# A change to a kernel

A Trainium2 kernel in raw Bass. Each change is traced through the code before it is run; then its result is given, and at the end why.

## The inputs

From the reference program:

~~~python
kernel_name = 'mk_conv_attn_hybrid_d4_conv_nchw512_r4_acbb0f'
~~~

The reference program's inputs, by name, type and shape:

~~~text
x: float32 [16, 128, 16, 16]
L0_conv_conv_w: float32 [32, 128, 1, 1]
L0_conv_conv_b: float32 [32]
L0_conv_conv_k_w: float32 [1, 2, 1, 1]
L0_conv_conv_k_b: float32 [1]
L0_conv_conv_k2_w: float32 [1, 2, 1, 1]
L0_conv_conv_k2_b: float32 [1]
L0_conv_conv_kernel_w: float32 [25, 1, 1, 1]
L0_conv_conv_kernel_b: float32 [25]
L0_conv_conv_kernel2_w: float32 [9, 1, 1, 1]
L0_conv_conv_kernel2_b: float32 [9]
L0_conv_adap_bias: float32 [32]
L0_conv_atrous_bias: float32 [32]
L0_conv_fuse_w: float32 [128, 64, 1, 1]
L0_conv_fuse_b: float32 [128]
L2_attn_Wq: float32 [128, 128]
L2_attn_bq: float32 [128]
L2_attn_Wk: float32 [128, 128]
L2_attn_bk: float32 [128]
L2_attn_Wv: float32 [128, 128]
L2_attn_bv: float32 [128]
L2_attn_Wo: float32 [128, 128]
L2_attn_bo: float32 [128]
L2_ffn_router_w: float32 [8, 128]
L2_ffn_w_gate: float32 [8, 128, 256]
L2_ffn_w_up: float32 [8, 128, 256]
L2_ffn_w_down: float32 [8, 256, 128]
L3_attn_Wq: float32 [128, 128]
L3_attn_Wkv: float32 [256, 128]
L3_ffn_Wg: float32 [128, 8]
L3_ffn_W: float32 [8, 128, 512]
L3_ffn_V: float32 [8, 128, 512]
L3_ffn_W2: float32 [8, 512, 128]
~~~

## The kernel

This version passes the check below. Parts that the changes do not touch are left out, as marked.

~~~python
from contextlib import ExitStack
import concourse.bass as bass
from concourse import mybir
F32 = mybir.dt.float32
F32R = mybir.dt.float32r
U32 = mybir.dt.uint32
I32 = mybir.dt.int32
ALU = mybir.AluOpType
ACT = mybir.ActivationFunctionType
AX_X = mybir.AxisListType.X
P = 128
N, C, H, W = 16, 128, 16, 16
# ... lines 13 to 20 left out
FR, FC = 21, 20
# ... lines 22 to 35 left out
class Kit:
    used = []
    def __init__(self, nc, ctx):
        self.nc, self.ctx = nc, ctx
    def sb(self, name, shape, dt=F32):
        return self.ctx.enter_context(self.nc.sbuf_tensor(name, shape, dt))
    def sem(self, name):
        s = self.ctx.enter_context(self.nc.semaphore(name))
# ... lines 44 to 81 left out
def clear_semaphores(nc):
    numbers = sorted(s.num for s in Kit.used)
    assert numbers[-1] - numbers[0] + 1 == len(numbers)
    Kit.used.clear()
    with nc.Block() as block:
# ... lines 87 to 97 left out
def adaptive_conv(nc, top, x_dram, cw_dram, cb_dram, f1_dram, f2_dram, fuse_dram, ab_dram, fb_dram,
                  taps_dram, scal_dram):
    X, ps = top.X, top.ps
    with ExitStack() as ctx:
        k = Kit(nc, ctx)
        xn = top.T[:].rearrange("p t c -> p (t c)")
        cw = k.sb("cw", [P, P])
        cb = k.sb("cb", [P, 1])
        f1 = k.sb("f1", [P, P])
        f2 = k.sb("f2", [P, P])
        fuse = k.sb("fuse", [2 * CM, P])
        ab = k.sb("ab", [2 * CM, 1])
        fb = k.sb("fb", [P, 1])
        taps = k.sb("taps", [P, 4, TAP_TILES])
        scal = k.sb("scal", [P, 6])
        gavg = top.gavg
        stats = k.sb("stats", [P, N, 6])
        mean_c = k.sb("mean_c", [P, N])
        dev = k.sb("dev", [P, N])
        sq = k.sb("sq", [P, N])
        shift = k.sb("shift_a", [P, N])
        pooled = k.sb("pooled", [P, N])
        g = k.sb("g", [P, N])
        kimg = k.sb("kimg", [P, N, TAP_TILES])
        kdom = k.sb("kdom", [P, TAP_TILES])
        counts = k.sb("counts", [P, 2, TAP_TILES])
        gk = k.sb("gk", [P, 2, N, TAP_TILES])
        cbias = k.sb("cbias", [P, 1])
        wimg = k.sb("wimg", [P, 2, TAP_TILES, P])
        fcol = k.sb("fcol", [P, N, FR * FC])
        frow = k.sb("frow", [P, N, FR * FC])
        fcol_v = fcol[:].rearrange("p n (r c) -> p n r c", c=FC)
        frow_v = frow[:].rearrange("p n (r c) -> p n r c", c=FC)
        x_in = [k.sem(f"x_in{i}") for i in range(4)]
        w_in, taps_in = k.sem("w_in"), k.sem("taps_in")
        pool_chain, dve_chain = k.sem("pool_chain_a"), k.sem("dve_chain_a")
        consts_ready, pads_ready = k.sem("consts_ready"), k.sem("pads_ready")
        mean_ready, mean_ps, var_ready, var_ps = (k.sem(s) for s in ("mean_rd", "mean_ps", "var_rd", "var_ps"))
        std_ready, xn_ready = k.sem("std_ready"), k.sem("xn_ready")
        pooled_ready, g_ps, g_ready, bias_ps = (k.sem(s) for s in ("pooled_rd", "g_ps", "g_rd", "bias_ps"))
        feat_ps, feat_act, shift_ready = k.sem("feat_ps"), k.sem("feat_act"), k.sem("shift_rd")
        wimg_ready, wimg_used, out_read = (k.sem(s) for s in ("wimg_rd", "wimg_used", "out_read"))
        wimg_half, lone_ready, gk_ready = k.sem("wimg_half"), k.sem("lone_rd"), k.sem("gk_rd")
# ... lines 141 to 147 stand in the diff
                sp.dma_start(X[:, i * (TOK // 4):(i + 1) * (TOK // 4)],
                             x_dram[:, i * (TOK // 4):(i + 1) * (TOK // 4)]).then_inc(x_in[i], 16)
            for dst, src in ((cw, cw_dram), (cb, cb_dram), (f1, f1_dram), (f2, f2_dram), (fuse, fuse_dram),
                             (ab, ab_dram), (fb, fb_dram)):
                sp.dma_start(dst[:], src).then_inc(w_in, 16)
            sp.dma_start(taps[:], taps_dram).then_inc(taps_in, 16)
            sp.dma_start(scal[:], scal_dram.partition_broadcast(P)).then_inc(taps_in, 16)
        @block.gpsimd
        def _(pool):
            step = Chain(pool, pool_chain)
            step(nc.gpsimd.memset(top.ident[:], 1.0))
            step(nc.gpsimd.affine_select(out=top.ident[:], in_=top.ident[:], compare_op=ALU.is_equal, fill=0.0,
                                         base=0, pattern=[[-1, P]], channel_multiplier=1))
            step(nc.gpsimd.memset(gavg[:], 1.0 / GN_GROUP))
            gv = gavg[:].rearrange("p (g r) -> p g r", r=GN_GROUP)
            step(nc.gpsimd.affine_select(out=gv, in_=gv, compare_op=ALU.is_ge, fill=0.0, base=0,
                                         pattern=[[-GN_GROUP, P // GN_GROUP], [0, GN_GROUP]], channel_multiplier=1))
# ... lines 165 to 172 stand in the diff
            act.wait_ge(std_ready, 1)
            nc.scalar.activation(top.rstd[:], VAR, ACT.Sqrt, bias=top.eps5[:]).then_inc(std_ready, 1)
            act.wait_ge(shift_ready, 1)
            def normed(pair):
                for a in range(2):
                    n = 2 * pair + a
                    last = nc.scalar.activation(xn[:, bass.ds(n * PIX, PIX)], X[:, bass.ds(n * PIX, PIX)], ACT.Identity,
# ... lines 180 to 185 stand in the diff
                    rows = slice(q * CM, (q + 1) * CM)
                    for dst, r0, c0 in ((fcol_v, 3, 3 - q), (frow_v, 3 - q, 2)):
                        o = dst[rows, bass.ds(2 * pair, 2), r0:r0 + H, c0:c0 + W]
# ... lines 189 to 194 stand in the diff
                    for t in LONE:
                        last = nc.scalar.activation(wimg[:, a, t, :], f1[:], ACT.Copy,
                                                    scale=gk[:, 0, bass.ds(n, 1), t])
                    last.then_inc(lone_ready, 1)
# ... lines 199 to 206 stand in the diff
                    normed(2 * i + b + 2)
                    lone_taps(2 * i + b)
            for b in range(2):
                features(N // 2 - 2 + b, b)
                lone_taps(N // 2 - 2 + b)
        @block.tensor
        def _(pe):
            pe.wait_ge(mean_ready, 1)
            pe.wait_ge(consts_ready, 1)
            nc.tensor.matmul(MEAN, gavg[:], mean_c[:], start=True, stop=True).then_inc(mean_ps, 1)
            pe.wait_ge(var_ready, 1)
            nc.tensor.matmul(VAR, gavg[:], sq[:], start=True, stop=True).then_inc(var_ps, 1)
            pe.wait_ge(w_in, 7 * 16)
            pe.wait_ge(pooled_ready, 1)
            nc.tensor.matmul(G, cw[:], pooled[:], start=True, stop=True).then_inc(g_ps, 1)
            pe.wait_ge(g_ready, 1)
            nc.tensor.matmul(BIAS, fuse[:], ab[:], start=True, stop=True).then_inc(bias_ps, 1)
            def features(pair, b):
                pe.wait_ge(xn_ready, pair + 1)
                nc.tensor.matmul(ps[:, b, :], cw[:], xn[:, bass.ds(pair * 2 * PIX, 2 * PIX)],
                                 start=True, stop=True).then_inc(feat_ps, 1)
            def convolve(pair, b):
                for a in range(2):
                    pe.wait_ge(wimg_ready, 2 * pair + a + 1)
                    pe.wait_ge(lone_ready, 2 * pair + a + 1)
                    for t in range(TAP_TILES):
                        src, r0, c0 = (fcol_v, 1 + t, 1) if t < KS else (frow_v, 1 + t - KS, KS - 1)
                        rhs = src[:, bass.ds(2 * pair + a, 1), r0:r0 + H, c0:c0 + W]
                        last = nc.tensor.matmul(ps[:, 2 + b, a * PIX:(a + 1) * PIX], wimg[:, a, t, :],
                                                rhs.rearrange("p n r c -> p (n r) c"),
                                                start=(t == 0), stop=(t == TAP_TILES - 1))
                    last.then_inc(wimg_used, 1)
            for b in range(2):
                features(b, b)
            keep_warm(nc, top, 3, 7, xn)
            with pe.Fori(0, N // 4 - 1) as i:
                for b in range(2):
                    pair = 2 * i + b
                    pe.wait_ge(feat_act, pair + 1)
                    pe.wait_ge(out_read, pair + 1)
                    convolve(pair, b)
                    features(pair + 2, b)
            for b in range(2):
                pair = N // 2 - 2 + b
                pe.wait_ge(feat_act, pair + 1)
                pe.wait_ge(out_read, pair + 1)
                convolve(pair, b)
        @block.vector
        def _(dve):
# ... lines 256 to 291 left out
            for m in range(2):
# ... lines 293 to 302 left out
                nc.vector.scalar_tensor_tensor(gk[:, m, :, :], kimg[:], 0.0, each(counts[:, m, :]), ALU.max,
                                               ALU.mult).then_inc(gk_ready, 1)
                dve.wait_ge(gk_ready, m + 1)
            dve.wait_ge(bias_ps, 1)
            step(nc.vector.tensor_tensor(cbias[:], BIAS, fb[:], ALU.add))
            def stationary(pair, a):
                n = 2 * pair + a
# ... lines 310 to 317 left out
                last.then_inc(wimg_ready, 1)
            def outputs(pair, b):
                dve.wait_ge(wimg_used, 2 * pair + 4)
                at = X[:, bass.ds(pair * 2 * PIX, 2 * PIX)]
                nc.vector.scalar_tensor_tensor(at, ps[:, 2 + b, :], cbias[:], at, ALU.add,
                                               ALU.add).then_inc(out_read, 1)
                dve.wait_ge(out_read, pair + 3)
                for a in range(2):
                    n = 2 * pair + a
                    nc.vector.bn_stats(top.gn_stats[:, bass.ds(n, 1), :].rearrange("p a s -> p (a s)"),
                                       X[:, bass.ds(n * PIX, PIX)])
            dve.sem_inc(wimg_used, 2)
            dve.sem_inc(out_read, 2)
            for a in range(2):
                stationary(0, a)
            with dve.Fori(0, N // 4 - 1) as i:
                for b in range(2):
                    for a in range(2):
                        stationary(2 * i + b + 1, a)
                    outputs(2 * i + b, b)
            for a in range(2):
                stationary(N // 2 - 1, a)
            outputs(N // 2 - 2, 0)
            outputs(N // 2 - 1, 1)
def box_conv(nc, top, load_next):
    X, T, ps = top.X, top.T, top.ps
    PH, PW = H + 2, W + 2
    with ExitStack() as ctx:
        k = Kit(nc, ctx)
        mean_c = k.sb("mean_c2", [P, N])
        dev = k.sb("dev2", [P, N])
        sq = k.sb("sq2", [P, N])
        shift = k.sb("shift", [P, N])
        pad = k.sb("pad", [P, 4, PH * PW])
        rows = k.sb("rows", [P, 4, PH * W])
        mid = k.sb("mid", [P, 4, PIX])
        gavg = top.gavg
        dve_chain = k.sem("dve_chain_b")
        mean_ready, mean_ps, var_ready, var_ps, std_ready, norm_ready = (
            k.sem(s) for s in ("b_mean_rd", "b_mean_ps", "b_var_rd", "b_var_ps", "b_std_rd", "b_norm_rd"))
        pad_ready, rows_half, rows_ready, mid_ready, tok_ps, tok_ready = (
# ... lines 359 to 365 stand in the diff
        @block.scalar
        def _(act):
            act.wait_ge(var_ps, 1)
            nc.scalar.activation(top.rstd[:], VAR, ACT.Sqrt, bias=top.eps5[:]).then_inc(std_ready, 1)
            act.wait_ge(norm_ready, 1)
            act.sem_inc(tok_ready, 4)
            def normed(at, first, last):
                act.wait_ge(rows_ready, at.n + 1)
                inner = pad[:, at.b4, :].rearrange("p (r c) -> p r c", c=PW)[:, 1:1 + H, 1:1 + W]
                nc.scalar.activation(inner, image(at.n).rearrange("p (r c) -> p r c", c=W), ACT.Identity,
                                     bias=shift[:, bass.ds(at.n, 1)],
                                     scale=top.rstd[:, bass.ds(at.n, 1)]).then_inc(pad_ready, 1)
            def tokens(at, first, last):
                act.wait_ge(tok_ps, at.n + 5)
                nc.scalar.activation(T[:, bass.ds(2 * at.n, 2), :].rearrange("p t c -> p (t c)"),
                                     ps[:, at.b4, 0:2 * P], ACT.Copy).then_inc(tok_ready, 1)
            pipeline(act, [(-2, normed), (1, tokens)], N)
        @block.gpsimd
        def _(pool):
            nc.gpsimd.memset(pad[:], 0.0).then_inc(rows_ready, 4)
            def middle(at, first, last):
                pool.wait_ge(rows_ready, at.n + 5)
                pool.wait_ge(tok_ps, at.n + 1)
                nc.gpsimd.tensor_tensor(mid[:, at.b4, :], image(at.n), rows[:, at.b4, W:W + PIX],
                                        ALU.add).then_inc(mid_ready, 1)
            pipeline(pool, [(0, middle)], N)
        @block.tensor
        def _(pe):
            pe.wait_ge(mean_ready, 1)
            nc.tensor.matmul(MEAN, gavg[:], mean_c[:], start=True, stop=True).then_inc(mean_ps, 1)
            pe.wait_ge(var_ready, 1)
            nc.tensor.matmul(VAR, gavg[:], sq[:], start=True, stop=True).then_inc(var_ps, 1)
            pe.sem_inc(tok_ps, 4)
            def transpose(at, first, last):
                pe.wait_ge(mid_ready, at.n + 1)
                pe.wait_ge(tok_ready, at.n + 1)
                for half in range(2):
                    o = ps[:, at.b4, half * P:(half + 1) * P]
                    row = half * P
                    nc.tensor.matmul(o, rows[:, at.b4, row:row + P], top.ident[:], start=True, stop=False)
                    nc.tensor.matmul(o, rows[:, at.b4, row + 2 * W:row + 2 * W + P], top.ident[:], start=False,
# ... lines 407 to 484 left out
def softmax_attention(nc, top, weights):
# ... lines 486 to 490 left out
    with ExitStack() as ctx:
        k = Kit(nc, ctx)
        wq, wk, wv, wo = weights.wq, weights.wk, weights.wv, weights.wo
        bq, bk, bv, bo = weights.bq, weights.bk, weights.bv, weights.bo
        w_in = weights.loaded
        upper = k.sb("upper", [P, 1])
        lower = k.sb("lower", [P, 1])
        warm = k.sb("warm", [P, 1])
        one_row = k.sb("one_row", [P, 1])
        xn = k.sb("xn_c", [P, 2, 2, C])
        xT = k.sb("xT_c", [P, 2, PIX])
        q32 = k.sb("q32", [P, 2, 2, PIX])
        k32 = k.sb("k32", [P, 2, 2, PIX])
        q_low = k.sb("q_low", [P, 2, PIX], F32R)
        qa = k.sb("qa", [P, 2, 2, PIX], F32R)
        qb = k.sb("qb", [P, 2, 2, PIX], F32R)
        ka = k.sb("ka", [P, 2, 2, PIX], F32R)
        kl = k.sb("kl", [P, 2, PIX])
        kb = k.sb("kb", [P, 2, 2, PIX], F32R)
        negmax = k.sb("negmax", [P, 2, 2, P])
        vaug = k.sb("vaug", [P, 2, 2, NH, 32])
        prob = k.sb("prob", [P, NH, 2, PIX])
        heads_T = k.sb("heads_T", [P, 2, PIX])
        inv = k.sb("inv", [P, 2 * NH])
        heads = k.sb("heads", [P, 2, P])
        att = k.sb("att", [P, PIX])
        masks_ready, chain, chain2, zeros_ready, passed_pool = (
            k.sem(f"c_{s}") for s in ("masks", "chain", "chain2", "zeros", "passed_pool"))
        xn_ready, xT_ps, xT_ready, q_ps, k_ps, v_ps = (
            k.sem(f"c_{s}") for s in ("xn_rd", "xT_ps", "xT_rd", "q_ps", "k_ps", "v_ps"))
        q_ready, k_ready, q_low_ready, qa_ready, ka_ready, kl_ready, kb_ready, v_ready = (
            k.sem(f"c_{s}") for s in ("q_rd", "k_rd", "q_low_rd", "qa_rd", "ka_rd", "kl_rd", "kb_rd", "v_rd"))
        max_ps, max_ready, maxT_ps, qb_ready, score_ps, prob_ready = (
            k.sem(f"c_{s}") for s in ("max_ps", "max_rd", "maxT_ps", "qb_rd", "score_ps", "prob_rd"))
        pv_ps, headsT_ready, heads_ps, inv_ready, heads_ready, att_ps, att_ready, out_ps, bo_added, tok_ready = (
            k.sem(f"c_{s}") for s in ("pv_ps", "headsT_rd", "heads_ps", "inv_rd", "heads_rd", "att_ps", "att_rd",
                                      "out_ps", "bo_added", "tok_rd"))
        Q = ps[:, 4, :].rearrange("p (g t) -> p g t", g=2)
        MAXT = Q
        K = ps[:, 5, :].rearrange("p (g t) -> p g t", g=2)
        PV = ps[:, 6, :].rearrange("p (g t) -> p g t", g=2)
        HEADS = ps[:, 6, :].rearrange("p (t g c) -> p t g c", t=2, g=2)
        ATT = ps[:, 6, 0:PIX]
# ... lines 534 to 540 stand in the diff
                body(n, n % 2, n)
            with eng.Fori(0, (N - 6) // 2) as i:
                for c in (2, 3):
                    body(2 * i + c, c % 2, None)
            for n in range(N - 4, N):
                body(n, n % 2, n)
        def image_exists(known, ahead):
            return known is None or 0 <= known + ahead < N
        def images_up_to(n, known):
            return n if known is None else min(n, N)
        @block.gpsimd
        def _(pool):
            nc.gpsimd.memset(vaug[:, 1], 0.0).then_inc(chain2, 1)
            pool.wait_ge(chain2, 1)
            nc.gpsimd.memset(vaug[:, 1, :, :, 0:1], 1.0).then_inc(zeros_ready, 1)
            pool.wait_ge(masks_ready, 1)
            pool.wait_ge(w_in, 9 * 16)
            def splits(m, b, fresh=False):
                if not fresh or b == 1:
                    pool.wait_ge(qa_ready, m)
                wait_apart(pool, q_ready, m + 1, passed_pool)
                nc.gpsimd.tensor_scalar(q_low[:], q32[:, b], lower[:], None, ALU.mult).then_inc(q_low_ready, 1)
                pool.wait_ge(q_low_ready, m + 1)
                if not fresh:
                    pool.wait_ge(score_ps, NH * m - NH)
                nc.gpsimd.tensor_tensor(qa[:, b], q32[:, b], q_low[:], ALU.subtract).then_inc(qa_ready, 1)
                wait_apart(pool, k_ready, m + 1, passed_pool)
                nc.gpsimd.tensor_copy(ka[:, b], k32[:, b]).then_inc(ka_ready, 1)
                pool.wait_ge(ka_ready, m + 1)
                if not fresh or b == 1:
                    pool.wait_ge(kb_ready, m)
                nc.gpsimd.tensor_tensor(kl[:], k32[:, b], ka[:, b], ALU.subtract).then_inc(kl_ready, 1)
                wait_apart(pool, kl_ready, m + 1, passed_pool)
                nc.gpsimd.tensor_scalar(kb[:, b], kl[:], upper[:], one_row[:], ALU.mult,
                                        ALU.add).then_inc(kb_ready, 1)
                wait_apart(pool, xn_ready, m + 1, passed_pool)
                t = T[:, bass.ds(2 * m, 2), :]
                nc.gpsimd.tensor_tensor(t, t, bo[:], ALU.add).then_inc(bo_added, 1)
            splits(0, 0, True)
            splits(1, 1, True)
            def period(n, b, known):
# ... lines 582 to 923 left out
class WeightSplit:
    WIDTH = 512
    def __init__(self, nc, k, moe, w_in_dram):
        self.nc, self.moe, self.dram = nc, moe, w_in_dram
        self.per_expert = 2 * moe.F // self.WIDTH
        self.pieces = moe.E * self.per_expert
        self.raw = k.sb(f"{moe.tag}_raw", [P, 2, self.WIDTH])
        self.loaded = [k.sem(f"{moe.tag}_raw_in{b}") for b in range(2)]
        self.high_ready, self.low_ready = k.sem(f"{moe.tag}_w_high_rd"), k.sem(f"{moe.tag}_w_low_rd")
# ... lines 933 to 935 left out
    def load(self, sp, i):
        if i >= 2:
            sp.wait_ge(self.low_ready, i - 1)
# ... lines 939 to 946 left out
    def low(self, eng, vector, i):
        eng.wait_ge(self.high_ready, i + 1)
        vector.tensor_tensor(self.piece(self.moe.w_low, i), self.raw[:, i % 2, :], self.piece(self.moe.w_high, i),
                             ALU.subtract).then_inc(self.low_ready, 1)
def linear_attention(nc, top, wq_dram, wkv_dram, first):
    T, ps, ident = top.T, top.ps, top.ident
    NH, HD = 8, 16
    EPS = 1e-6
    ONES = 8
    AW = C + ONES
    with ExitStack() as ctx:
        k = Kit(nc, ctx)
        wq = k.sb("e_wq", [P, C])
        wkv = k.sb("e_wkv", [P, 2 * C])
        own = k.sb("e_own", [P, AW])
        yg = k.sb("e_yg", [P, 4, 2, 2, C])
        mean_var = k.sb("e_mean_var", [P, TILES, 2])
        log_var = k.sb("e_log_var", [P, TILES])
        rstd = k.sb("e_rstd", [P, TILES])
        shift = k.sb("e_shift", [P, TILES])
        xn = k.sb("e_xn", [P, 2, 2, C])
        xT = k.sb("e_xT", [P, 2, PIX])
        q_exp = k.sb("e_q_exp", [P, PIX])
        q_pos = k.sb("e_q_pos", [P, PIX])
        q = k.sb("e_q", [P, 2, PIX])
        k_exp = k.sb("e_k_exp", [P, 2, C])
        k_pos = k.sb("e_k_pos", [P, 2, C])
        kf = k.sb("e_k", [P, 2, 2, C])
        v = k.sb("e_v", [P, 2, 2, AW])
        kv = k.sb("e_kv", [P, 2, AW])
        inv = k.sb("e_inv", [P, 2, 2, NH])
        heads = k.sb("e_heads", [P, 2, 2, C])
        w_in, chain_pool, own_ready, ones_ready = (
            k.sem(f"e_{s}") for s in ("w_in", "chain_pool", "own_rd", "ones_rd"))
        gathered = [k.sem(f"e_gathered{b}") for b in range(4)]
        first_added, combined, stats_ready, var_ready, log_ready, rstd_ready, shift_ready = (
            k.sem(f"e_{s}") for s in ("first_added", "combined", "stats_rd", "var_rd", "log_rd", "rstd_rd", "shift_rd"))
        xn_ready, xT_ps, xT_ready, q_ps, kv_ps, q_parts, kv_parts, qf_ready, kf_ready = (
            k.sem(f"e_{s}") for s in ("xn_rd", "xT_ps", "xT_rd", "q_ps", "kv_ps", "q_parts", "kv_parts",
                                      "qf_rd", "kf_rd"))
        sum_ps, sum_ready, out_ps, inv_ready, heads_ready, tok_ready = (
            k.sem(f"e_{s}") for s in ("sum_ps", "sum_rd", "out_ps", "inv_rd", "heads_rd", "tok_rd"))
        XT = lambda b: ps[:, 4 * b, 0:PIX]
        Q = lambda b: ps[:, 4 * b, PIX:2 * PIX]
# ... lines 991 to 997 stand in the diff
            sp.dma_start(wkv[:], wkv_dram).then_inc(w_in, 16)
        @block.gpsimd
        def _(pool):
            step = Chain(pool, chain_pool)
            def gather(n):
                if n >= 4:
                    pool.wait_ge(combined, n - 3)
                for t in range(2):
                    for c in range(2):
                        tile = 2 * n + t
                        nc.gpsimd.indirect_dma_start(
                            yg[:, n % 4, t, c, :], None, first.y_dram,
                            bass.IndirectOffsetOnAxis(ap=first.slot[:, c, tile:tile + 1],
                                                      axis=0)).then_inc(gathered[n % 4], 16)
            def add_output(n):
                pool.wait_ge(heads_ready, n + 3)
                t = T[:, 2 * n:2 * n + 2, :]
                nc.gpsimd.tensor_tensor(t, t, heads[:, n % 2], ALU.add).then_inc(tok_ready, 1)
            gather(0)
            nc.gpsimd.memset(v[:, :, :, C:], 1.0).then_inc(ones_ready, 1)
            step(nc.gpsimd.memset(own[:], 1.0))
            gather(1)
            for cols, within in ((own[:, 0:C].rearrange("p (h d) -> p h d", d=HD), [[0, HD]]), (own[:, C:], [])):
                step(nc.gpsimd.affine_select(out=cols, in_=cols, compare_op=ALU.is_ge, fill=0.0, base=0,
                                             pattern=[[-HD, NH]] + within, channel_multiplier=1))
                step(nc.gpsimd.affine_select(out=cols, in_=cols, compare_op=ALU.is_ge, fill=0.0, base=HD - 1,
                                             pattern=[[HD, NH]] + within, channel_multiplier=-1))
            nc.gpsimd.memset(top.pool_scratch[:], 0.0).then_inc(own_ready, 1)
            pool.sem_inc(tok_ready, 2)
            gather(2)
            gather(3)
            for n in range(4, N + 8):
                if n < N:
                    gather(n)
                if n >= 8:
                    add_output(n - 8)
        @block.scalar
        def _(act):
            nc.scalar.preload_act_table_set("natural_log_exp_and_others")
            act.wait_ge(ones_ready, 1)
# ... lines 1038 to 1168 left out
def route(nc, top, moe, router_dram, w_out_dram, split=None):
# ... lines 1170 to 1182 left out
    with ExitStack() as ctx:
        k = Kit(nc, ctx)
# ... lines 1185 to 1189 left out
        logits = sb("logits", [P, TILES, E])
        rest = sb("rest", [P, TILES, E])
        same = sb("same", [P, TILES, E])
        chosen = sb("chosen", [P, 2, TILES, E])
        both = sb("both", [P, TILES, E])
        best = sb("best", [P, 2, TILES])
        rank = sb("rank", [P, TILES])
        ratio = sb("ratio", [P, TILES])
        scan = sb("scan", [P, 2, TILES, E])
        total = sb("total", [P, TILES, E])
        place = sb("place", [P, TILES, E])
        beyond = sb("beyond", [P, E, TILES])
        used = sb("used", [P, E])
        ends = sb("ends", [P, 2, E])
        base = sb("base", [P, E])
        slot = sb("slot", [P, 2, TILES])
        slot_i = sb("slot_i", [P, 2, TILES], I32)
        part_i = sb("part_i", [P, 2, 2, TILES], I32)
        part = sb("part", [P, 2, 2, TILES])
        passed = sb("passed", [P, SLOT_TILES, E])
        tile_expert = sb("tile_expert", [P, SLOT_TILES])
        descending = sb("descending", [P, E])
        up_to = sb("up_to", [P, P])
        multiples = sb("multiples", [P, TILES])
        number = sb("number", [P, TILES])
        before = sb("before", [P, P])
        ones = sb("ones", [P, P])
        tile_hot = sb("tile_hot", [P, 2, GROUP, 2, TABLE])
        column = sb("column", [P, 2, GROUP, 2, TABLE], F32R)
        row = sb("row", [P, 2, 2, GROUP, P], F32R)
        found = sb("found", [P, 2, SLOT_TILES])
        token = sb("token", [P, SLOT_TILES])
        empty = sb("empty", [P, SLOT_TILES])
        target = sb("target", [P, SLOT_TILES])
        router_in, xn_stored, chain, chain_pool, consts_ready = sem(
            "router_in", "xn_stored", "chain", "chain_pool", "consts_rd")
        xn_ready, xT_ps, xT_ready, logit_ps, logit_ready = sem("xn_rd", "xT_ps", "xT_rd", "logit_ps", "logit_rd")
        gap_ready, ratio_ready, both_ready, count_ps, row_ready, table_ps = sem(
            "gap_rd", "ratio_rd", "both_rd", "count_ps", "row_rd", "table_ps")
        part_ready, tile_ready, column_ready = sem("part_rd", "tile_rd", "column_rd")
# ... lines 1230 to 1236 stand in the diff
            sp.dma_start(router[:], router_dram).then_inc(router_in, 16)
            groups = moe.xn_dram.rearrange("(p g t) c -> g p t c", p=P, t=GROUP)
            for g in range(TILES // GROUP):
                sp.wait_ge(xn_ready, g + 1)
                sp.dma_start(groups[g], xn[:, g * GROUP:(g + 1) * GROUP, :]).then_inc(xn_stored, 16)
            sp.dma_start(moe.w_out[:], w_out_dram).then_inc(moe.weights_in, 16)
            if split is not None:
                for i in range(split.pieces):
                    split.load(sp, i)
            sp.wait_ge(xn_stored, 16 * (TILES // GROUP))
        @block.gpsimd
        def _(pool):
            step = Chain(pool, chain_pool)
            whole = dict(allow_small_or_imprecise_dtypes=True)
            nc.gpsimd.iota(up_to[:], pattern=[[1, P]], base=0, channel_multiplier=0, **whole)
            nc.gpsimd.iota(descending[:], pattern=[[-1, E]], base=E, channel_multiplier=0, **whole)
            nc.gpsimd.iota(multiples[:], pattern=[[P, TILES]], base=0, channel_multiplier=0, **whole)
            nc.gpsimd.iota(number[:], pattern=[[1, TILES]], base=1, channel_multiplier=TILES, **whole)
            nc.gpsimd.memset(ones[:], 1.0)
            step(nc.gpsimd.memset(before[:], 1.0))
            nc.gpsimd.affine_select(out=before[:], in_=before[:], compare_op=ALU.is_ge, fill=0.0, base=-1,
                                    pattern=[[1, P]], channel_multiplier=-1).then_inc(consts_ready, 1)
            if split is not None:
                for i in range(split.pieces):
                    split.high_on_pool(pool, i)
                    split.low(pool, nc.gpsimd, i)
        @block.scalar
        def _(act):
            norm_on_scalar(act)
            act.sem_inc(logit_ready, 2)
            def copy_group(g, b):
                act.wait_ge(xT_ps, g + 1)
                act.wait_ge(logit_ps, g + 1)
                nc.scalar.activation(xT[:, b, :], ps[:, b, :], ACT.Copy).then_inc(xT_ready, 1)
            def copy_logits(g, b):
                act.wait_ge(logit_ps, g + 3)
                nc.scalar.activation(logits[:, bass.ds(g * GROUP, GROUP), :].rearrange("p t e -> p (t e)"),
                                     ps[:, 2 + b, 0:GROUP * E], ACT.Copy).then_inc(logit_ready, 1)
            copy_group(0, 0)
            with act.Fori(0, TILES // GROUP // 2 - 1) as i:
                for b in range(2):
                    copy_group(2 * i + b + 1, 1 - b)
                    copy_logits(2 * i + b, b)
            copy_group(TILES // GROUP - 1, 1)
            copy_logits(TILES // GROUP - 2, 0)
            copy_logits(TILES // GROUP - 1, 1)
            act.wait_ge(gap_ready, 1)
            nc.scalar.activation(ratio[:], rank[:], ACT.Exp).then_inc(ratio_ready, 1)
            act.sem_inc(column_ready, 2)
            def columns(g, b, first, last):
                act.wait_ge(tile_ready, g + 1)
                act.wait_ge(table_ps, g + 1)
                for t in range(GROUP):
                    ins = nc.scalar.activation(column[:, b, t], tile_hot[:, b, t], ACT.Copy,
                                               scale=number[:, bass.ds(g * GROUP + t, 1)])
                ins.then_inc(column_ready, 1)
            group_loop(act, columns)
        @block.tensor
        def _(pe):
            keep_warm(nc, top, 3, 7)
            pe.wait_ge(router_in, 16)
            pe.sem_inc(logit_ps, 2)
            pe.sem_inc(xT_ready, 2)
            def transpose_group(g):
                pe.wait_ge(xn_ready, g + 1)
                pe.wait_ge(xT_ready, g + 1)
                for t in range(GROUP):
                    last = nc.tensor.transpose(ps[:, g % 2, t * P:(t + 1) * P], xn[:, g * GROUP + t, :], ident[:])
                last.then_inc(xT_ps, 1)
# ... lines 1306 to 1411 left out
            dve.wait_ge(ratio_ready, 1)
            step(nc.vector.tensor_scalar(moe.weight[:, 0], ratio[:], 1.0, None, ALU.add))
            step(nc.vector.reciprocal(moe.weight[:, 0], moe.weight[:, 0]))
            nc.vector.tensor_tensor(moe.weight[:, 1], ratio[:], moe.weight[:, 0], ALU.mult)
            dve.wait_ge(table_ps, TILES // GROUP + 2)
            step(nc.vector.tensor_copy(found[:], FOUND[:, :, 0:SLOT_TILES]))
            step(nc.vector.tensor_tensor(token[:], found[:, 0], found[:, 1], ALU.add))
            nc.vector.tensor_scalar(moe.gather[:], token[:], 1.0, 0.0, ALU.subtract, ALU.max)
            if moe.by_slot:
                return
            nc.vector.tensor_scalar(empty[:], token[:], 0.0, NEVER, ALU.is_equal, ALU.mult)
            step(nc.vector.tensor_scalar(target[:], token[:], 2.0, -2.0, ALU.mult, ALU.add))
            step(nc.vector.tensor_tensor(target[:], target[:], empty[:], ALU.add))
            nc.vector.scalar_tensor_tensor(moe.scatter[:], found[:, 1], 0.0, target[:], ALU.is_gt, ALU.add)
def experts(nc, top, moe, split=None):
    ps, ident = top.ps, top.ident
    F, TILES_IN = moe.F, moe.SLOT_TILES
    CHUNKS = F // P
    AHEAD = 4
    RING = 8
    tag = moe.tag
    with ExitStack() as ctx:
        k = Kit(nc, ctx)
        sb = lambda name, shape, dt=F32: k.sb(f"{tag}_{name}", shape, dt)
        sem = lambda *names: [k.sem(f"{tag}_{s}") for s in names]
        xg = sb("xg", [P, 4, C])
        xT = sb("x_high", [P, 2, P], F32R)
        xT_low = sb("x_low", [P, 2, P], F32R)
        silu = sb("silu", [P, 2, F])
        h = sb("h", [P, 2, F])
        hT = sb("hT", [P, 2, F])
        y = sb("y", [P, RING, C])
        gathered = sem(*(f"gathered{b}" for b in range(4)))
        stored = sem(*(f"stored{b}" for b in range(RING)))
        xT_ps, x_high_ready, x_ready, gu_ps, silu_ready, h_ready, h_ps, hT_ready, y_ps, y_ready = sem(
            "xT_ps", "x_high_rd", "x_rd", "gu_ps", "silu_rd", "h_rd", "h_ps", "hT_rd", "y_ps", "y_rd")
        wide = 2 * F > 512
        GATE = lambda n: ps[:, 2 * (n % 2), 0:F] if wide else ps[:, n % 2, 0:F]
        UP = lambda n: ps[:, 2 * (n % 2) + 1, 0:F] if wide else ps[:, n % 2, F:2 * F]
        HT = lambda n: ps[:, (4 if wide else 2) + n % 2, 0:F]
# ... lines 1452 to 1458 stand in the diff
                if split is not None:
                    for i in range(2):
                        split.load(sp, i)
                def store(n):
                    sp.wait_ge(y_ready, n + 1)
                    sp.dma_start(moe.y_dram[n * P:(n + 1) * P, :], y[:, n % RING]).then_inc(stored[n % RING], 16)
                for n in range(TILES_IN + 3):
                    if split is not None and n + 2 < split.pieces:
                        split.load(sp, n + 2)
                    if n >= 3:
                        store(n - 3)
                for b in range(RING):
                    sp.wait_ge(stored[b], 16 * ((TILES_IN - b + RING - 1) // RING))
        @block.gpsimd
        def _(pool):
            def gather(n):
                if n >= 4:
                    pool.wait_ge(xT_ps, n - 3)
                nc.gpsimd.indirect_dma_start(
                    xg[:, n % 4, :], None, moe.xn_dram,
                    bass.IndirectOffsetOnAxis(ap=moe.gather[:, n:n + 1], axis=0)).then_inc(gathered[n % 4], 16)
            def scatter(n):
                pool.wait_ge(y_ready, n + 1)
                nc.gpsimd.indirect_dma_start(
                    moe.y_dram, bass.IndirectOffsetOnAxis(ap=moe.scatter[:, n:n + 1], axis=0),
                    y[:, n % RING, :], None, bounds_check=TOK * moe.TOP - 1,
                    oob_is_err=False).then_inc(stored[n % RING], 16)
            for n in range(AHEAD):
                gather(n)
            for n in range(TILES_IN):
                if n + AHEAD < TILES_IN:
                    gather(n + AHEAD)
                if not moe.by_slot and n >= 3:
                    scatter(n - 3)
            if not moe.by_slot:
                for n in range(TILES_IN - 3, TILES_IN):
                    scatter(n)
                for b in range(RING):
                    pool.wait_ge(stored[b], 16 * ((TILES_IN - b + RING - 1) // RING))
        @block.tensor
# ... lines 1499 to 1560 left out
        def _(act):
# ... lines 1562 to 1578 left out
            for n in range(TILES_IN + 1):
                if n < TILES_IN:
                    gate(n)
                if n + 2 < TILES_IN:
                    copy_x(n + 2)
                if n >= 1:
                    copy_h(n - 1)
                if split is not None and n < split.pieces:
                    split.high_on_scalar(act, n)
        @block.vector
        def _(dve):
            def low_x(n):
                dve.wait_ge(x_high_ready, n + 1)
                nc.vector.tensor_tensor(xT_low[:, n % 2, :], XT(n), xT[:, n % 2, :], ALU.subtract).then_inc(x_ready, 1)
            def hidden(n):
                dve.wait_ge(silu_ready, n + 1)
                if n >= 2:
                    dve.wait_ge(h_ps, n - 1)
                nc.vector.tensor_tensor(h[:, n % 2, :], UP(n), silu[:, n % 2, :], ALU.mult).then_inc(h_ready, 1)
            def result(n):
                dve.wait_ge(y_ps, n + 1)
                if n >= RING:
                    dve.wait_ge(stored[n % RING], 16 * (n // RING))
                nc.vector.tensor_copy(y[:, n % RING, :], Y(n)).then_inc(y_ready, 1)
            for n in range(2):
                low_x(n)
            for n in range(TILES_IN + 2):
                if n < TILES_IN:
                    hidden(n)
                if n + 2 < TILES_IN:
                    low_x(n + 2)
                if n >= 2:
                    result(n - 2)
                if split is not None and n < split.pieces:
                    split.low(dve, nc.vector, n)
def combine(nc, top, moe, out):
    T = top.T
    with ExitStack() as ctx:
        k = Kit(nc, ctx)
        tag = moe.tag
        PARTS = 8
        STEP = TILES // PARTS
        ys = k.sb(f"{tag}_ys", [P, TILES, moe.TOP, C])
# ... lines 1622 to 1628 stand in the diff
            for i in range(PARTS):
                sp.dma_start(ys[:, i * STEP:(i + 1) * STEP], parts[i]).then_inc(ys_in[i], 16)
            out_parts = out.rearrange("(i t p) c -> i p t c", t=STEP, p=P)
            for i in range(PARTS):
                sp.wait_ge(added, i + 1)
                sp.dma_start(out_parts[i], T[:, i * STEP:(i + 1) * STEP, :]).then_inc(stored, 16)
            sp.wait_ge(stored, 16 * PARTS)
        @block.scalar
        def _(act):
            for i in range(PARTS):
                act.wait_ge(ys_in[i], 16)
                for t in range(i * STEP, (i + 1) * STEP):
                    ins = nc.scalar.activation(ys[:, t, 1], ys[:, t, 1], ACT.Copy, scale=moe.weight[:, 1, t:t + 1])
                ins.then_inc(scaled, 1)
        @block.gpsimd
        def _(pool):
            for i in range(PARTS):
                tiles = slice(i * STEP, (i + 1) * STEP)
                pool.wait_ge(scaled, i + 1)
                pool.wait_ge(first_added, i + 1)
                nc.gpsimd.tensor_tensor(T[:, tiles], T[:, tiles], ys[:, tiles, 1], ALU.add).then_inc(added, 1)
        @block.vector
        def _(dve):
            for i in range(PARTS):
                dve.wait_ge(ys_in[i], 16)
                for t in range(i * STEP, (i + 1) * STEP):
                    ins = nc.vector.scalar_tensor_tensor(T[:, t, :], ys[:, t, 0], moe.weight[:, 0, t:t + 1], T[:, t, :],
                                                         ALU.mult, ALU.add)
                ins.then_inc(first_added, 1)
class Top:
    def __init__(self, nc, ctx):
        k = Kit(nc, ctx)
        self.X = k.sb("X", [P, TOK])
        self.T = k.sb("T", [P, TILES, C])
        self.ps = ctx.enter_context(nc.psum_tensor("ps", [P, 8, 512], F32))
        self.ident = k.sb("ident", [P, P])
        self.pool_scratch = k.sb("pool_scratch", [P, 1])
        self.gavg = k.sb("gavg", [P, P])
        self.eps5 = k.sb("eps5", [P, 1])
        self.mean = k.sb("mean", [P, N])
        self.rstd = k.sb("rstd", [P, N])
# ... lines 1670 to 1731 left out
def program(nc, d, out):
    Kit.used.clear()
    with ExitStack() as ctx:
        top = Top(nc, ctx)
# ... lines 1736 to 1742 left out
        first_tables = Tables(nc, Kit(nc, ctx), "d")
        second = Moe(nc, Kit(nc, ctx), 512, "f", None)
# ... lines 1745 to 1770 left out
~~~

## The check

Each version is built for the chip and then run in the instruction-level simulator with its race detector on. The run must end, and the outputs must be finite and agree with the reference within bounds. A version can fail by a data race, a semaphore race, a deadlock, NaN or inf, wrong values, a read of memory that it has not written, or a refusal by the build. The simulator fills memory that was never written with NaN and refuses most reads of bytes that still belong to an earlier tile. The race detector takes semaphore waits and drains, with what follows from them, as order. Queue order serves between TensorE's matmuls and transposes, except in the row-tile case below; on another engine it does not order a compute instruction's write after an earlier compute instruction's read, whatever the distance. It also counts as data races, when nothing orders them, two engines on one PSUM bank and 32-partition quadrant, reads included; two matmuls from different row tiles of one tiling mode into one bank and quadrant; and two Pool instructions in which different Q7 cores both read or both write the same 16 partitions, the cores being counted from each operand's start partition. A wait on an engine's compute instruction covers its earlier compute instructions. Most reads of SBUF or PSUM bytes last written under another tensor's name are refused, padding included.

## Change 1, to the kernel above

~~~diff
--- before.py
+++ after.py
@@ -141,7 +141,7 @@
         BOTH, LONE = (0, 2, 4, 5, 6), (1, 3)
         MEAN, VAR = ps[:, 4, 0:N], ps[:, 4, N:2 * N]
         G, BIAS = ps[:, 5, 0:N], ps[:, 5, N:N + 1]
-        block = ctx.enter_context(nc.Block())
+        block = ctx.enter_context(nc.Block(no_gpsimd_drain=True))
         @block.sync
         def _(sp):
             for i in range(4):
@@ -165,8 +165,14 @@
             nc.gpsimd.affine_select(out=gv, in_=gv, compare_op=ALU.is_ge, fill=0.0, base=GN_GROUP - 1,
                                     pattern=[[GN_GROUP, P // GN_GROUP], [0, GN_GROUP]],
                                     channel_multiplier=-1).then_inc(consts_ready, 1)
-            nc.gpsimd.memset(fcol[:], 0.0)
-            nc.gpsimd.memset(frow[:], 0.0).then_inc(pads_ready, 1)
+            def clear(pair):
+                nc.gpsimd.memset(fcol[:, 2 * pair:2 * pair + 2, :], 0.0)
+                nc.gpsimd.memset(frow[:, 2 * pair:2 * pair + 2, :], 0.0).then_inc(pads_ready, 1)
+            for pair in range(3):
+                clear(pair)
+            pool.wait_ge(gk_ready, 2)
+            for pair in range(3, N // 2):
+                clear(pair)
         @block.scalar
         def _(act):
             act.wait_ge(var_ps, 1)
@@ -180,6 +186,7 @@
                                                 bias=shift[:, bass.ds(n, 1)], scale=top.rstd[:, bass.ds(n, 1)])
                 last.then_inc(xn_ready, 1)
             def features(pair, b):
+                act.wait_ge(pads_ready, pair + 1)
                 act.wait_ge(feat_ps, pair + 1)
                 src = ps[:, b, :].rearrange("p (n r c) -> p n r c", n=2, c=W)
                 for q in range(QUADS):
@@ -189,6 +196,7 @@
                         last = nc.scalar.activation(o, src[rows], ACT.Relu, bias=cb[rows])
                 last.then_inc(feat_act, 1)
             def lone_taps(pair):
+                act.wait_ge(gk_ready, 2)
                 for a in range(2):
                     n = 2 * pair + a
                     act.wait_ge(wimg_used, n + 1)
@@ -199,8 +207,6 @@
             for pair in range(2):
                 normed(pair)
             act.wait_ge(w_in, 7 * 16)
-            act.wait_ge(pads_ready, 1)
-            act.wait_ge(gk_ready, 2)
             with act.Fori(0, N // 4 - 1) as i:
                 for b in range(2):
                     features(2 * i + b, b)
@@ -359,7 +365,7 @@
             k.sem(s) for s in ("pad_rd", "rows_half", "rows_rd", "mid_rd", "tok_ps", "tok_rd"))
         MEAN, VAR = ps[:, 4, 0:N], ps[:, 4, N:2 * N]
         image = lambda n: X[:, bass.ds(n * PIX, PIX)]
-        block = ctx.enter_context(nc.Block())
+        block = ctx.enter_context(nc.Block(no_gpsimd_drain=True))
         @block.sync
         def _(sp):
             load_next(sp)
@@ -534,7 +540,7 @@
         OUT = ps[:, 6, PIX:2 * PIX]
         XT = ps[:, 7, 0:PIX]
         V = ps[:, 7, PIX:2 * PIX]
-        block = ctx.enter_context(nc.Block())
+        block = ctx.enter_context(nc.Block(no_gpsimd_drain=True))
         norm_on_vector, norm_on_scalar = prepare_norm(nc, top, block, k, "c")
         def periods(eng, body):
             for n in range(2):
@@ -991,7 +997,7 @@
         KV = lambda b: ps[:, 4 * b + 1, :].rearrange("p (t w c) -> p t w c", t=2, w=2)
         SUM = lambda b: ps[:, 4 * b + 2, 0:AW]
         OUT = lambda b: ps[:, 4 * b + 3, 0:2 * AW].rearrange("p (t c) -> p t c", t=2)
-        block = ctx.enter_context(nc.Block())
+        block = ctx.enter_context(nc.Block(no_gpsimd_drain=True))
         @block.sync
         def _(sp):
             sp.dma_start(wq[:], wq_dram).then_inc(w_in, 16)
@@ -1230,7 +1236,7 @@
         PLACE = ps[:, 4, 0:TILES * E]
         TOTAL = ps[:, 4, TILES * E:2 * TILES * E]
         FOUND = ps[:, 5:7, 0:TABLE]
-        block = ctx.enter_context(nc.Block())
+        block = ctx.enter_context(nc.Block(no_gpsimd_drain=True))
         norm_on_vector, norm_on_scalar = prepare_norm(nc, top, block, k, tag)
         @block.sync
         def _(sp):
@@ -1452,7 +1458,7 @@
         XT = lambda n: ps[:, 6 if wide else 4 + n % 2, 0:P]
         Y = lambda n: ps[:, 7 if wide else 6 + n % 2, 0:C]
         OWN = 1 if wide else 2
-        block = ctx.enter_context(nc.Block())
+        block = ctx.enter_context(nc.Block(no_gpsimd_drain=True))
         if moe.by_slot:
             @block.sync
             def _(sp):
@@ -1622,7 +1628,7 @@
         ys_in = [k.sem(f"{tag}_ys_in{i}") for i in range(PARTS)]
         scaled, first_added, added, stored = (
             k.sem(f"{tag}_{s}") for s in ("scaled", "first_added", "added", "stored"))
-        block = ctx.enter_context(nc.Block())
+        block = ctx.enter_context(nc.Block(no_gpsimd_drain=True))
         @block.sync
         def _(sp):
             parts = moe.y_dram.rearrange("(p i t c) d -> i p t c d", t=STEP, p=P, c=moe.TOP)
~~~

### Trace

1. The diff, hunk by hunk.
- 141: `adaptive_conv` block gets `no_gpsimd_drain=True`; touches all Pool work of that block.
- 165: two whole memsets become `clear(pair)` on `fcol`/`frow` images 2·pair and 2·pair+1; `pads_ready` counts 1..8; Pool waits `gk_ready >= 2` after pair 2.
- 180: ScalarE `features` waits `pads_ready >= pair + 1`.
- 189: `lone_taps` waits `gk_ready >= 2`.
- 199: the two waits before the loop are removed.
- 359, 534, 991, 1230, 1452, 1622: the same flag on `box_conv`, `softmax_attention`, `linear_attention`, `route`, `experts`, `combine`.

2. Shapes. `fcol` and `frow` are `[P, N, FR * FC]` = [128, 16, 420] fp32 in SBUF, legal for a GpSimd memset. Pair 0 clears images 0:2, pair 2 clears 4:6, pair 3 clears 6:8, pair 7 clears 14:16. `range(3)` and `range(3, 8)` cover all 16 images once, under the same tensor names. No space is added.

3. `pads_ready` counts. Only the `frow` memset increments: `memset(frow[:, 2 * pair:2 * pair + 2, :], 0.0).then_inc(pads_ready, 1)`. Is the `fcol` memset covered? The check states that a wait on an engine's compute instruction covers its earlier compute instructions, and the `fcol` memset of the pair precedes the `frow` one. ScalarE calls `features(2 * i + b, b)` for i in 0..2 (N // 4 − 1 = 3), pairs 0..5, then `features(N // 2 - 2 + b, b)`, pairs 6 and 7. Waits are 1, 2, …, 6, 7, 8; Pool gives 8. One engine increments, one step per pair, so value p+1 names the memset of pair p. The write `dst[rows, bass.ds(2 * pair, 2), r0:r0 + H, c0:c0 + W]` lands in the images that this memset cleared.

4. TensorE reads of the borders. `convolve` reads `src[:, bass.ds(2 * pair + a, 1), r0:r0 + H, c0:c0 + W]`, zeros included. It follows `pe.wait_ge(feat_act, pair + 1)`, incremented by the last Relu of ScalarE `features(pair)`, which followed `pads_ready >= pair + 1`. Can a later clear hit bytes in use? Clear 3 writes images 6 and 7 while `convolve(0)` reads images 0 and 1: disjoint bytes. The chain closes it for pair 7 with `feat_act >= 8`.

5. Pool neighbours. The 16 memsets write disjoint ranges and all start at partition 0, so each Q7 core counts the same 16 partitions in every instruction. The Trainium skill, "GPSIMD Engine Reference", warns that consecutive Pool instructions are no barrier between cores when one core reads what another wrote; memsets read nothing. The instruction before them writes `gavg`, another tensor.

6. Can `pool.wait_ge(gk_ready, 2)` close a cycle? `gk_ready` comes from VectorE: `scalar_tensor_tensor(gk[:, m, :, :], ...).then_inc(gk_ready, 1)` for m = 0, 1. Lines 256 to 291 and 293 to 302 are left out. In the passing version ScalarE stood at `act.wait_ge(gk_ready, 2)` before any `features`, so 2 was reached without any feature, `feat_act` or `lone_ready` increment. The only Pool work behind the new wait is clears 3..7, whose printed waiter is ScalarE `features`. ScalarE's work before the loop is unchanged. So `gk_ready` reaches 2 independently, clears 3..7 run, and `features(3)` gets 4.

7. Moved ScalarE wait. `features(0, 0)` may now run before `gk` exists. It reads `ps[:, b, :]` (banks 0, 1) after `feat_ps >= pair + 1` and `cb` after `act.wait_ge(w_in, 7 * 16)`, which stays. Does bank 0 collide with VectorE? The printed VectorE PSUM operands in that stretch are `BIAS` in bank 5 and later banks 2+b; `MEAN`/`VAR` are bank 4. TensorE writes bank 0 again in `features(pair + 2, b)` only after `feat_act >= pair + 1`; `keep_warm(nc, top, 3, 7, xn)` has its body left out. `gk` is read only by `scale=gk[:, 0, bass.ds(n, 1), t]` in `lone_taps`, which now opens with the wait. From the second call on the value is already 2, the final count, so no other increment can meet it.

8. The flag. By its name it drops the GpSimd drain at the end of the block; the builder's definition is not printed and the Trainium skill does not say. The question is then which Pool instruction or Pool-issued DMA lacks a semaphore wait inside its block, since `ExitStack` frees the SBUF tensors and `clear_semaphores` (body left out) clears the counts later.

9. `adaptive_conv`: the last Pool instruction is the `frow` memset of pair 7; ScalarE waits `pads_ready >= 8`, covering everything earlier, `ident` and `gavg` included. `box_conv`: the last is `tensor_tensor(mid[...]).then_inc(mid_ready, 1)` for n = 15, met by `pe.wait_ge(mid_ready, at.n + 1)` = 16. Both end with all Pool work observed by another engine.

10. `softmax_attention`: `splits` ends with `tensor_tensor(t, t, bo[:], ALU.add).then_inc(bo_added, 1)`. The Pool `period` body and the waiter of `bo_added` lie in lines 582 to 923, left out.

11. `linear_attention`: gathers n = 0..15 add 4 × 16 to `gathered[n % 4]`; the waits on them are left out. The last Pool instruction is `add_output(15)` (n = 23, 23 − 8), writing `T[:, 30:32, :]`, reading `heads[:, 1]`, raising `tok_ready` to 2 + 16 = 18. Does anyone wait for 18? The start value `pool.sem_inc(tok_ready, 2)` fits a guard for the two `heads` slots, a wait of n + 1 with largest value 16, which covers `add_output(13)`. No printed line waits for 17 or 18; lines 1038 to 1168 are left out. `route` next reads `T` for its norm. Should the flag remove all ordering of Pool compute at block end, and no left-out line wait for 18, this write would race that read. That depends on unseen lines and the builder.

12. `route`: the constants end in `then_inc(consts_ready, 1)`, with the waiter left out. With `split`, Pool's last is `split.low(pool, nc.gpsimd, i)`, raising `low_ready` to `pieces`. `load` waits `low_ready >= i - 1`, at most `pieces` − 2, so the last two `low` writes to `w_low` have no printed waiter in the block. Whether `program` passes a split to `route` is left out; the question stays open as in step 11.

13. `experts`: scatters are closed by `pool.wait_ge(stored[b], 16 * ((TILES_IN - b + RING - 1) // RING))` for all 8 slots, full multiples of 16. The waits on `gathered` are in the TensorE part left out. `combine`: the last Pool add raises `added` to 8, met by `sp.wait_ge(added, i + 1)` at i = 7, and `sp.wait_ge(stored, 16 * PARTS)` ends the block.

14. Weighing. The restructured clears and moved waits are ordered by printed lines, the counts agree, and no cycle forms. No fault follows with certainty. The open risk is a data race on the Pool tail of `linear_attention` (`T[:, 30:32, :]`) or of `route`, resting on unseen waits and on what the flag leaves at block end. The riskiest access in the printed restructuring is ScalarE's Relu write into images 6..15 against the delayed clears, closed by `act.wait_ge(pads_ready, pair + 1)`. The forecast is a pass, with a data race the likeliest alternative.

Verdict before the run: it passes the check (chance of passing: 62 in 100).

### Result

The version failed with a data race.

~~~text
RaceCondition: Single-core race (core 0)
WRITE(f_raw) without proper synchronization with prior op READ(d_raw) which is Pool instruction #165, but this WRITE is only synchronized with Pool instructions through #164. The current op is SDMA packets on HWDGE queue of SP (qSPDynamicHW) engines 0,1,2,3,4,5,6,7,8,9,10,11,12,13,14,15 (#41 on engine 0).
Prior Instruction I-4118 :  PL TensorTensor wait:S[d_w_high_rd]>=8 out=[dt.float32r@d_w_low_set+3584:[[4096, 128], [1, 512]]] in=[dt.float32@d_raw_set+512:[[1024, 128], [1, 512]], dt.float32r@d_w_high_set+3584:[[4096, 128], [1, 512]]] op=AluOpType.subtract  update:S[d_w_low_rd]++1
Current Instruction I-4904 :  SP DMACopy out=[dt.float32@f_raw_set+512:[[1024, 128], [1, 512]]] in=[dt.float32@in_f_in_set+512:[[8192, 128], [1, 512]]] queue=qSPDynamicHW mode=Copy oob_is_err=True cce_op=AluOpType.bypass single_packet=False ant_dge_precooked=True  update:S[f_raw_in1]+=16
~~~

## Trying a fix

Step 12 found the Pool tail: `split.low` for i = 7 waits `d_w_high_rd` >= 8. Its `d_raw` read (#165) lacks a waiter before SP's `f_raw` load i = 1. Each Pool must end by waiting its tail; step 11's `tok_ready` likely needs likewise.

~~~diff
--- before.py
+++ after.py
@@ -1038,4 +1038,5 @@
                 if n >= 8:
                     add_output(n - 8)
+            pool.wait_ge(tok_ready, N + 2)
         @block.scalar
         def _(act):
@@ -1267,4 +1268,5 @@
                     split.high_on_pool(pool, i)
                     split.low(pool, nc.gpsimd, i)
+                pool.wait_ge(split.low_ready, split.pieces)
         @block.scalar
         def _(act):
~~~

The Pool now leaves `route` only after `low_ready` reaches `pieces`, so what follows the block is ordered after #165. In `linear_attention` the count is 2 + 16 = 18, which is `N + 2`. Both values are final counts raised by Pool work already issued, so no cycle forms. The remaining risk is another Pool tail, likely in left-out lines of `softmax_attention`, or a later block that the first fault hid; a pass is likelier. Chance of passing: 85 in 100.

The patched version passed the check.

The two hunks ran together; the wait on `low_ready` is the one on the semaphore that #165 raises, so the run bears out that it cures this fault. Nothing ran on a chip. It gives up any overlap of Pool's last `low` with the block end. The `tok_ready` hunk was a guess at left-out lines, not tested alone, and may be more order than needed. "Each Pool must end by waiting its tail" is false: in `combine`, `sp.wait_ge(added, i + 1)` waits for Pool's last add.

## Why change 1 failed

The check's rule decides: between Pool and a DMA, only semaphore waits and drains, with what follows from them, order a write after a read. The block's GpSimd drain protected these lines until `no_gpsimd_drain=True`, going by its name, removed it. A chip is exposed too: the Trainium skill, "PSUM — Partial Sum Buffer", says a sequencer waits only for dispatch, whereas a drain waits for idle.

The trace in hindsight. Step 12 reached the instruction, then stopped: "the question stays open as in step 11". Step 14 named a race on the Pool tail of `route` as an open risk but still forecast a pass, which needed the block end to order Pool work without the drain, a left-out wait for the last `low`, or no split in `route`.

Step 12 followed the `w_low` write; the read of `raw`, and the unguarded first two `split.load` calls in `experts`, went unvisited. That the message's `f_raw` load is one of these calls is inferred, since the calls in `program` are left out. Its "last two `low` writes" is likely one too many: Pool's wait on `high_ready` for the last piece covers the earlier `low`. Step 7's "`gk` is read only by" holds for printed lines only.

Step 11's suspicion of `linear_attention`, which step 14 named first, is not what the message reported. The patched version adds a wait there, so its pass does not tell whether those lines would have raced.

To carry over. When a change removes the GpSimd drain at block ends, take each block's last Pool instruction and compare its final semaphore value with the largest wait on it. If no wait reaches that value and nothing else orders the instruction, both its reads and its writes are unordered against conflicting accesses to the same bytes in later blocks.
